# Pre-summed adjacency counts for the in-degree and attention-mask matmuls, with a reordered unit schedule and a new split of the mask columns

A Trainium2 kernel in raw Bass, reviewed for correctness before it was run.

## The reference

~~~python
import numpy as np
import jax
import jax.numpy as jnp
def _softmax(x, axis=-1):
    return jax.nn.softmax(x, axis=axis)
def _gelu(x):
    return jax.nn.gelu(x, approximate=True)
def _silu(x):
    return jax.nn.silu(x)
def _sigmoid(x):
    return jax.nn.sigmoid(x)
def _layernorm(x, axis=-1, eps=1e-05):
    m = jnp.mean(x, axis=axis, keepdims=True)
    v = jnp.var(x, axis=axis, keepdims=True)
    return (x - m) / jnp.sqrt(v + eps)
def _scatter_add(tgt, idx, src, axis=0):
    return tgt.at[idx].add(src)
def _segment_sum(src, seg, n):
    return jax.ops.segment_sum(src, seg, n)
kernel_name = 'mk_gnn_preln_d2_gnn_r32_8db48f'
def setup_inputs(seed: int=0):
    np.random.seed(seed)
    _w = jnp.asarray
    def _rec_inputs():
        import jax
        import jax.numpy as jnp
        _gk = jax.random.key(seed)
        x = -6.415e-05 + 1 * jax.random.normal(jax.random.fold_in(_gk, 1), (625, 512), jnp.float32)
        src = jax.random.randint(jax.random.fold_in(_gk, 2), (10000,), 0, 625, jnp.int32)
        dst = jax.random.randint(jax.random.fold_in(_gk, 3), (10000,), 0, 625, jnp.int32)
        _o = jnp.argsort(dst, stable=True)
        src = src[_o]
        dst = dst[_o]
        edge_type_3 = jax.random.randint(jax.random.fold_in(_gk, 13), (10000,), 0, 3, jnp.int32)
        node_type_3 = jax.random.randint(jax.random.fold_in(_gk, 14), (625,), 0, 3, jnp.int32)
        return (x, src, dst, edge_type_3, node_type_3)
    x, src, dst, edge_type_3, node_type_3 = _rec_inputs()
    def _L0_gnn_setup():
        import jax, jax.numpy as jnp
        import numpy as np
        N_NODES = 625
        N_EDGES = 150000
        D_IN = 512
        D_OUT = 512
        N_REL = 3
        N_NT = 3
        key = jax.random.key(seed)
        ks = jax.random.split(key, 8)
        x = jax.random.normal(ks[0], (N_NODES, D_IN), dtype=jnp.float32)
        W_rel = jax.random.normal(ks[1], (N_REL, D_IN, D_OUT), dtype=jnp.float32) * 0.02
        b_rel = jnp.zeros((N_REL, D_OUT), dtype=jnp.float32)
        W_self = jax.random.normal(ks[2], (N_NT, D_IN, D_OUT), dtype=jnp.float32) * 0.02
        b_self = jnp.zeros((N_NT, D_OUT), dtype=jnp.float32)
        edge_src = jax.random.randint(ks[3], (N_EDGES,), 0, N_NODES, dtype=jnp.int32)
        edge_dst = jax.random.randint(ks[4], (N_EDGES,), 0, N_NODES, dtype=jnp.int32)
        edge_type = jax.random.randint(ks[5], (N_EDGES,), 0, N_REL, dtype=jnp.int32)
        node_type = jax.random.randint(ks[6], (N_NODES,), 0, N_NT, dtype=jnp.int32)
        return {'x': x, 'W_rel': W_rel, 'b_rel': b_rel, 'W_self': W_self, 'b_self': b_self, 'edge_src': edge_src, 'edge_dst': edge_dst, 'edge_type': edge_type, 'node_type': node_type}
    _L0_gnn_all = _L0_gnn_setup()
    _L0_gnn_in = {k: v for k, v in _L0_gnn_all.items() if k in ('W_rel', 'b_rel', 'W_self', 'b_self')}
    del _L0_gnn_all
    def _L1_gnn_setup():
        import jax, jax.numpy as jnp
        import numpy as np
        from math import sqrt
        N = 50000
        E = 25000
        D_EMB = 512
        DK = 64
        DV = 64
        HEADS = 8
        def _attention_message(Q, K, V, senders, receivers, n_nodes):
            scale = 1.0 / sqrt(Q.shape[-1])
            scores = jnp.einsum('ehd,ehd->eh', Q[receivers], K[senders]) * scale
            smax = jax.ops.segment_max(scores, receivers, num_segments=n_nodes)
            ex = jnp.exp(scores - smax[receivers])
            denom = jax.ops.segment_sum(ex, receivers, num_segments=n_nodes)
            att = ex / denom[receivers]
            out = jax.ops.segment_sum(att[:, :, None] * V[senders], receivers, num_segments=n_nodes)
            return (out, att)
        key = jax.random.key(seed)
        k1, k2, k3, k4 = jax.random.split(key, 4)
        x = jax.random.normal(k1, (N, D_EMB), dtype=jnp.float32)
        edge_index = jax.random.randint(k2, (2, E), 0, N, dtype=jnp.int64)
        out_qkv = (2 * DK + DV) * HEADS
        W_qkv = jax.random.normal(k3, (out_qkv, D_EMB), dtype=jnp.float32) / sqrt(D_EMB)
        b_qkv = jnp.zeros((out_qkv,), dtype=jnp.float32)
        W_ff = jax.random.normal(k4, (D_EMB, DV * HEADS), dtype=jnp.float32) / sqrt(DV * HEADS)
        b_ff = jnp.zeros((D_EMB,), dtype=jnp.float32)
        return {'x': x, 'edge_index': edge_index, 'W_qkv': W_qkv, 'b_qkv': b_qkv, 'W_ff': W_ff, 'b_ff': b_ff}
    _L1_gnn_all = _L1_gnn_setup()
    _L1_gnn_in = {k: v for k, v in _L1_gnn_all.items() if k in ('W_qkv', 'b_qkv', 'W_ff', 'b_ff')}
    del _L1_gnn_all
    return {'x': x, 'src': src, 'dst': dst, 'edge_type_3': edge_type_3, 'node_type_3': node_type_3, 'L0_gnn_W_rel': _L0_gnn_in['W_rel'], 'L0_gnn_b_rel': _L0_gnn_in['b_rel'], 'L0_gnn_W_self': _L0_gnn_in['W_self'], 'L0_gnn_b_self': _L0_gnn_in['b_self'], 'L1_gnn_W_qkv': _L1_gnn_in['W_qkv'], 'L1_gnn_b_qkv': _L1_gnn_in['b_qkv'], 'L1_gnn_W_ff': _L1_gnn_in['W_ff'], 'L1_gnn_b_ff': _L1_gnn_in['b_ff']}
def reference(x, src, dst, edge_type_3, node_type_3, L0_gnn_W_rel, L0_gnn_b_rel, L0_gnn_W_self, L0_gnn_b_self, L1_gnn_W_qkv, L1_gnn_b_qkv, L1_gnn_W_ff, L1_gnn_b_ff):
    import jax
    import jax.numpy as jnp
    def _L0_gnn_ref(x, W_rel, b_rel, W_self, b_self, edge_src, edge_dst, edge_type, node_type):
        import jax, jax.numpy as jnp
        import numpy as np
        N_NODES = 625
        N_EDGES = 150000
        D_IN = 512
        D_OUT = 512
        N_REL = 3
        N_NT = 3
        xr = jnp.einsum('nd,rde->rne', x, W_rel)
        msg = xr[edge_type, edge_src] + b_rel[edge_type]
        agg = jax.ops.segment_sum(msg, edge_dst, num_segments=N_NODES)
        xs = jnp.einsum('nd,tde->tne', x, W_self)
        h_self = xs[node_type, jnp.arange(N_NODES)] + b_self[node_type]
        return jax.nn.relu(h_self + agg)
    def _L1_gnn_ref(x, edge_index, W_qkv, b_qkv, W_ff, b_ff):
        import jax, jax.numpy as jnp
        import numpy as np
        from math import sqrt
        N = 50000
        E = 25000
        D_EMB = 512
        DK = 64
        DV = 64
        HEADS = 8
        def _attention_message(Q, K, V, senders, receivers, n_nodes):
            scale = 1.0 / sqrt(Q.shape[-1])
            scores = jnp.einsum('ehd,ehd->eh', Q[receivers], K[senders]) * scale
            smax = jax.ops.segment_max(scores, receivers, num_segments=n_nodes)
            ex = jnp.exp(scores - smax[receivers])
            denom = jax.ops.segment_sum(ex, receivers, num_segments=n_nodes)
            att = ex / denom[receivers]
            out = jax.ops.segment_sum(att[:, :, None] * V[senders], receivers, num_segments=n_nodes)
            return (out, att)
        n_nodes = x.shape[0]
        qkv = x @ W_qkv.T + b_qkv
        Q, K, V = jnp.split(qkv, [DK * HEADS, 2 * DK * HEADS], axis=-1)
        Q = Q.reshape(n_nodes, HEADS, DK)
        K = K.reshape(n_nodes, HEADS, DK)
        V = V.reshape(n_nodes, HEADS, DV)
        senders, receivers = (edge_index[0], edge_index[1])
        msg, _ = _attention_message(Q, K, V, senders, receivers, n_nodes)
        out = msg.reshape(n_nodes, HEADS * DV) @ W_ff.T + b_ff
        return out
    edge_index = jnp.stack([src, dst])
    h = jnp.maximum(_layernorm(x, axis=-1), 0.0)
    x = x + _L0_gnn_ref(h, L0_gnn_W_rel, L0_gnn_b_rel, L0_gnn_W_self, L0_gnn_b_self, src, dst, edge_type_3, node_type_3)
    h = jnp.maximum(_layernorm(x, axis=-1), 0.0)
    x = x + _L1_gnn_ref(h, edge_index, L1_gnn_W_qkv, L1_gnn_b_qkv, L1_gnn_W_ff, L1_gnn_b_ff)
    return x
_drawn_inputs = setup_inputs
def setup_inputs(seed=0):
    import zlib
    import numpy as np
    out = dict(_drawn_inputs(seed))
    spreads = {'L0_gnn_b_rel': (0.0, 0.1),
     'L0_gnn_b_self': (0.0, 0.1),
     'L1_gnn_b_qkv': (0.0, 0.1),
     'L1_gnn_b_ff': (0.0, 0.1)}
    factors = {}
    for name, (base, spread) in spreads.items():
        noise = np.random.default_rng([zlib.crc32(name.encode()), seed]).standard_normal(out[name].shape)
        drawn = base * np.exp(spread * noise) if base else spread * noise
        out[name] = jnp.asarray(drawn.astype(out[name].dtype))
    for name, factor in factors.items():
        out[name] = (out[name] * factor).astype(out[name].dtype)
    return out
~~~

## The kernel before

This version passed the check below.

Parts that the change does not touch are left out, as marked.

~~~python
from contextlib import ExitStack
import concourse.bass as bass
from concourse import mybir
F32 = mybir.dt.float32
F32R = mybir.dt.float32r
F16 = mybir.dt.float16
F8 = mybir.dt.float8e4
U32 = mybir.dt.uint32
I32 = mybir.dt.int32
ALU = mybir.AluOpType
ACT = mybir.ActivationFunctionType
AX = mybir.AxisListType
P = 128
BIG = 1.0e30
EPS = 1e-5
EXACT16 = 2048
def gnn_kernel(nc, x_d, src_d, dst_d, etype_d, ntype_d, wrel_d, brel_d, wself_d, bself_d,
               wqkv_d, bqkv_d, wff_d, bff_d, out_d):
    N, D = x_d.shape
    E = src_d.shape[0]
    R = wrel_d.shape[0]
    T = wself_d.shape[0]
    DK = 64
    H = D // DK
    KD = D // P
    NT = -(-N // P)
    NP = NT * P
    LAST = N - (NT - 1) * P
    EVEN = LAST // 16 * 16
    EL = 125
    EC = E // EL
    WIN = 32
    NW = NP // WIN
    G, F = 6, 1
    PIPE_FROM, PIPE_OVER = 8, 11
    HALF = NP // 2
    SORTED = NT + T - 1
    SP = SORTED * P
    KEYS = NT * R * WIN
    SCALE = float(DK) ** -0.5
    BG = 32
    BROWS = 2 * BG + R + T
    NS, NPR = 3, 6
    assert (N, D, E, R, T) == (625, 512, 10000, 3, 3) and EC * EL == E
    with ExitStack() as ctx:
        def sb(name, shape, dt):
            return ctx.enter_context(nc.sbuf_tensor(name, shape, dt))
        def sem(name):
            return ctx.enter_context(nc.semaphore(name))
# ... lines 50 to 88 left out
        Z_BYTES = 2 * KD * NP * 4
        W_BYTES = 2 * KD * D * 4
        RAW_BYTES = KD * D * 4
        ctx.enter_context(nc.sbuf_tensor("arena", [P, 167936 // 4], F32))
# ... lines 93 to 112 left out
        further_key = place("further_key", o_r4 + 53632, [P, F, KEYS], F16)
        further_row = place("further_row", o_r4 + 54592, [P, F, P], F16)
        iota = place("iota", o_r4 + 54848, [P, KEYS], F16)
        picked = place("picked", o_r4 + 55808, [P, 2, NW * G], F32)
        picked_row = place("picked_row", o_r4 + 61504, [P, NW * G], F16)
        pick = place("pick", o_r4 + 56768, [EC, NW, G], F32)
        pick_iota = place("pick_iota", o_r4 + 57248, [EC, NW, G], F32)
        tiles_i = place("tiles_i", o_r4 + 57728, [EC, 2, EL], I32)
        mcount = place("mcount", o_r4 + 39040, [P, 2, 512], F32)
        edges_f = place("edges_f", o_r4 + 58752, [EC, 3, EL], F32)
        below = place("below", o_r4 + 60256, [P, P], F32)
        ones = place("ones", o_r4 + 60768, [P, P], F32)
        tile_iota = place("tile_iota", o_r4 + 61280, [P, 8], F32)
        full = place("full", o_r4 + 61312, [P, NT], F32)
        above = place("above", o_r4 + 61344, [P, T, NT], F32)
        place_f = place("place_f", o_r4 + 61408, [P, NT, T], F32)
        place_n = place("place_n", o_r4 + 61472, [P, NT], F32)
        zero_rows = place("zero_rows", o_ss, [P, D], F32)
        mlog = place("mlog", o_r4 + 43136, [P, 2, 512], F32)
        self_sum = place("self_sum", o_ss, [P, NT, D], F32)
        in0 = place("in0", o_z0, [P, NT, D], F32)
        wqkvT = place("wqkvT", o_r4, [P, 2, KD, 3 * D], F32R)
        wffT = place("wffT", o_r4 + 49152, [P, 2, KD, D], F32R)
        q_st = place("q_st", o_z0, [P, H, NP], F32R)
        k_hi = place("k_hi", o_z0 + 20480, [P, H, NP], F32R)
        k_lo = place("k_lo", o_z0 + 40960, [P, H, NP], F32R)
        v_sb = place("v_sb", o_z0 + 61440, [P, NT, D], F32)
        qk_f = place("qk_f", o_ss, [P, 2, NP], F32)
        s_sb = place("s_sb", o_r4, [P, NS, NP], F32)
        p_sb = place("p_sb", o_r4 + 7680, [P, NPR, NP], F32)
        pT = place("pT", o_z1, [P, NT * H, P], F32)
        msg_f = place("msg_f", o_r4 + 23040, [P, KD, P], F32)
        r_sb = place("r_sb", o_r4 + 25088, [P, KD, P], F32)
        msgT = place("msgT", o_r4 + 27136, [P, 2, 2, KD, P], F32R)
        sorted_d = nc.dram_tensor("sorted_rows", [SP, D], F32, kind="Internal").ap()
        self_d = nc.dram_tensor("self_rows", [SP, D], F32, kind="Internal").ap()
        banks = ctx.enter_context(nc.psum_tensor("banks", [P, 8, 512], F32))
# ... lines 150 to 180 left out
        s_self = sem("s_self")
        s_var = sem("s_var")
        s_factor = sem("s_factor")
        s_std = sem("s_std")
        s_y0 = sem("s_y0")
        s_y = sem("s_y")
        s_h16hi = sem("s_h16hi")
        s_whi = sem("s_whi")
        s_wlo = sem("s_wlo")
        s_unit = sem("s_unit")
        s_uhi = sem("s_uhi")
        s_ufree = sem("s_ufree")
        s_gemm = sem("s_gemm")
        s_acc = sem("s_acc")
        s_mc = sem("s_mc")
        s_ln = sem("s_ln")
        s_h16lo = sem("s_h16lo")
        s_mask = sem("s_mask")
        s_qk = sem("s_qk")
        s_qhi = sem("s_qhi")
        s_kcp = sem("s_kcp")
        s_kcl = sem("s_kcl")
        s_kcd = sem("s_kcd")
        s_sc = sem("s_sc")
        s_smax = sem("s_smax")
# ... lines 206 to 210 left out
        s_norm = sem("s_norm")
        s_rb = sem("s_rb")
        s_rsb = sem("s_rsb")
        s_msg = sem("s_msg")
        s_mhi = sem("s_mhi")
        s_mlo = sem("s_mlo")
        s_ff = sem("s_ff")
        s_xb = sem("s_xb")
        s_fin = sem("s_fin")
        s_out = [sem("s_out0"), sem("s_out1")]
        def z_units(r):
            return [("z", r, dt, half) for dt in range(KD) for half in range(2)]
        schedule = [("cnt", 0, 0), ("cnt", 1, 0)] + z_units(0) + z_units(1)
        for it in range(NT):
            schedule += [("gemm", 0, it), ("m", it, 0), ("m", it, 1)]
        schedule += z_units(2)
        wt_units = [("wt", g, kt) for g in range(3) for kt in range(KD)]
        for it in range(NT):
            schedule += [("gemm", 1, it)] + wt_units[3 * it:3 * it + 3]
        schedule += [("wt", 3, 0), ("wt", 3, 1)]
        for it in range(NT):
            schedule += [("gemm", 2, it), ("sum", it)]
            if it >= 2:
                schedule.append(("h2T", it - 2, 0))
            schedule.append(("ln", it))
            if it == 0:
                schedule += [("wt", 3, 2), ("wt", 3, 3)]
        schedule += [("v", 0, 0), ("v", 1, 0), ("h2T", 3, 0), ("v", 2, 0), ("h2T", 4, 0), ("v", 3, 0), ("v", 4, 0)]
        schedule += [("k", a, half) for a in range(KD) for half in range(2)]
        schedule += [("q", a, half) for a in range(KD) for half in range(2)]
        ring = [u for u in schedule if u[0] not in ("gemm", "sum", "ln")]
        number = {u: n for n, u in enumerate(ring)}
        def bank(u):
            return banks[:, 5 + number[u] % 3, :]
        pipe_side = {w: [] for w in range(NW)}
        pipe_side[PIPE_FROM] += [("turn", 0), ("turn", 1)]
        for t in range(SORTED):
            pipe_side[PIPE_FROM + t * PIPE_OVER // SORTED] += [("self", t)] + [("turn", t + 2)] * (t + 2 < SORTED)
        pipe = [u for w in range(NW) for u in pipe_side[w]]
        pipe_no = {u: n for n, u in enumerate(pipe)}
        def pipe_bank(u):
            return banks[:, 2 + pipe_no[u] % 3, :]
        act_units = [u for u in ring if u[0] in ("z", "wt", "h2T", "q", "k")]
        act_done = {u: n + 1 for n, u in enumerate(act_units)}
        m_units = [u for u in ring if u[0] == "m"]
        def m_cols(part):
            return (0, 4 * P) if part == 0 else (4 * P, P)
        TURN, PV, RB, FF, FF_STEP = 3.2, 2.8, 10.8, 2.2, 0.3
        placed = []
        for n in range(NT * H):
            placed += [(n, "score", n), (n + 0.1, "smax", n), (n + 0.7, "exp", n)]
        turn_at = [TURN + 4 * f / NT for f in range(NT * NT * H // 4)]
        for f, at in enumerate(turn_at):
            placed += [(at, "turn", f), (at + 0.1, "fill", f)]
        pv_at = [turn_at[((2 * n + 2) * NT - 1) // 4] + PV for n in range(NT * KD)]
        placed += [(at, "pv", n) for n, at in enumerate(pv_at)]
        for it in range(NT):
            msg_at = max(pv_at[(it + 1) * KD - 1], it * H + RB) + 0.1
            placed += [((it + 1) * H, "norm", it), (it * H + RB, "rb", it)]
# ... lines 270 to 273 left out
        KCOPY = [(a, hh) for a in range(KD) for hh in range(2)]
        KCOPY_DVE = [(a, 1) for a in range(KD - 2, KD)]
        KCOPY_POOL = [c for c in KCOPY if c not in KCOPY_DVE]
        def split_count(n):
            return 4 * min(n, KD) + 2 * max(n - KD, 0)
        WINDOW_CHUNKS, PICK, PICKED, BOUNDS, EDGE_KEYS, MASKS, BIASES = 3, 6, 7, 10, 11, 14, 16
        BIASES_IN = 9 * 16
        FILLS = 25
# ... lines 282 to 284 left out
        def _(sp):
# ... lines 286 to 319 left out
            for it in range(NT):
                rows = P if it < NT - 1 else EVEN
                sp.wait_ge(s_fin, it + 1)
                sp.dma_start(out_d[it * P:it * P + rows, :], ybuf[0:rows, it % 2, :]).then_inc(s_out[it % 2], 16)
            it = NT - 1
            sp.dma_start(out_d[it * P + EVEN:N, :], ybuf[EVEN:LAST, it % 2, :]).then_inc(s_out[it % 2], 16)
# ... lines 326 to 328 left out
        def _(pool):
            nc.gpsimd.memset(ntype_i[:], 0).then_inc(s_fill, 1)
            nc.gpsimd.memset(xs[:, NT - 1, :], 0.0).then_inc(s_fill, 1)
            nc.gpsimd.memset(ident[:], 0.0).then_inc(s_fill, 1)
            pool.wait_ge(s_fill, 3)
            nc.gpsimd.affine_select(out=ident[:], in_=ident[:], compare_op=ALU.not_equal, fill=1.0, base=0,
                                    pattern=[[-1, P]], channel_multiplier=1).then_inc(s_fill, 1)
# ... lines 336 to 346 left out
            nc.gpsimd.memset(edge_keys[:], 0.0).then_inc(s_fill, 1)
            pool.wait_ge(s_fill, 4)
            nc.gpsimd.tensor_copy(ident16[:], ident[:]).then_inc(s_fill, 1)
            nc.gpsimd.memset(zero_rows[:], 0.0).then_inc(s_fill, 1)
            nc.gpsimd.memset(ones[:], 1.0).then_inc(s_fill, 1)
# ... lines 352 to 354 left out
            nc.gpsimd.iota(full[:], [[P, NT]], base=0, channel_multiplier=0,
                           allow_small_or_imprecise_dtypes=True).then_inc(s_fill, 1)
            pool.wait_ge(s_fill, 17)
            nc.gpsimd.memset(full[:, 0:1], -1.0).then_inc(s_fill, 1)
            nc.gpsimd.affine_select(out=below[:], in_=ones[:], compare_op=ALU.is_gt, fill=0.0, base=0,
                                    pattern=[[1, P]], channel_multiplier=-1).then_inc(s_fill, 1)
            nc.gpsimd.memset(sel6[:], 0.0).then_inc(s_fill, 1)
            nc.gpsimd.memset(mask6[:], 0.0).then_inc(s_fill, 1)
            nc.gpsimd.memset(eps_c[:], EPS).then_inc(s_fill, 1)
            pool.wait_ge(s_fill, 20)
            for r in range(R):
                nc.gpsimd.memset(sel6[:, r, r:BROWS:BG], 1.0).then_inc(s_fill, 1)
            def weights_lo(q, kt):
                pool.wait_ge(s_whi, q + 1)
                nc.gpsimd.tensor_tensor(w_hl[q % 2][:, 1, kt], raw[q % 2][:, kt],
                                        w_hl[q % 2][:, 0, kt].bitcast(F32), ALU.subtract).then_inc(s_wlo, 1)
            pool.wait_ge(s_place, 1)
            pool.wait_ge(s_zero, 16)
            for it in range(NT):
                pool.wait_ge(s_y0, it + 1)
                nc.gpsimd.indirect_dma_start(sorted_d, bass.IndirectOffsetOnAxis(ap=place_u[:, it:it + 1], axis=0),
                                             in0[:, it, :], None).then_inc(s_scat, 16)
            for it in range(NT):
                pool.wait_ge(s_h16hi, it + 1)
                nc.gpsimd.tensor_tensor(h16[:, 1, it, :], in0[:, it, :], h16[:, 0, it, :], ALU.subtract
                                        ).then_inc(s_h16lo, 1)
            for kt in range(KD):
                weights_lo(0, kt)
            pool.wait_ge(s_kept, 16 * SORTED)
            for it in range(NT):
                nc.gpsimd.indirect_dma_start(self_sum[:, it, :], None, self_d,
# ... lines 386 to 389 left out
            for n, u in enumerate(m_units):
                _, it, part = u
                c0, cn = m_cols(part)
                pool.wait_ge(s_ln, n + 1)
                pool.wait_ge(s_ufree, number[u] + 1)
                nc.gpsimd.tensor_tensor(mask_add[:, it, c0:c0 + cn], mask_add[:, it, c0:c0 + cn],
                                        mlog[:, n % 2, 0:cn], ALU.subtract).then_inc(s_mask, 1)
            for kt in range(KD):
                weights_lo(2, kt)
            for it in range(NT):
                pool.wait_ge(s_bias, BIASES_IN)
                pool.wait_ge(s_y, it + 1)
                nc.gpsimd.tensor_tensor(xs[:, it, :], xs[:, it, :], bff_rows[:], ALU.add).then_inc(s_xb, 1)
            pool.wait_ge(s_xb, NT)
            for n, (a, hh) in enumerate(KCOPY_POOL):
                pool.wait_ge(s_qk, split_count(a + 1))
                if n:
                    pool.wait_ge(s_kcl, n)
                me, other = 64 * hh, 64 - 64 * hh
                nc.gpsimd.tensor_copy(k_lo[other:other + 64, 2 * a + hh, :],
                                      k_lo[me:me + 64, 2 * a + hh, :].bitcast(F32)).then_inc(s_kcl, 1)
            pool.wait_ge(s_kcl, len(KCOPY_POOL))
            for n in range(NT * KD):
                it, a = divmod(n, KD)
                pool.wait_ge(s_mhi, n + 1)
                nc.gpsimd.tensor_tensor(msgT[:, it % 2, 1, a], msg_f[:, a], msgT[:, it % 2, 0, a].bitcast(F32),
                                        ALU.subtract).then_inc(s_mlo, 1)
        @block.scalar
        def _(act):
# ... lines 419 to 426 left out
            for g in range(3):
                act.dma_start(b_raw[g * BG:g * BG + R, :], brel_d).then_inc(s_bias, 16)
                act.dma_start(b_raw[g * BG + R:g * BG + R + T, :], bself_d).then_inc(s_bias, 16)
            def weights_hi(q):
                act.wait_ge(s_raw[q % 2], 16 * (q // 2 + 1))
                if q < 2:
                    act.wait_ge(s_pipe, len(pipe))
                else:
                    act.wait_ge(s_gemm, q - 1)
# ... lines 436 to 440 left out
            def store_window(w):
                act.wait_ge(s_slot, G * (w + 1))
                nc.scalar.activation(adjT[:, :, :, w * WIN:(w + 1) * WIN],
                                     banks[:, w % 2, 0:NT * R * WIN].rearrange("p (t r i) -> p t r i", t=NT, r=R),
                                     ACT.Copy).then_inc(s_adj, 1)
            act.wait_ge(s_fill, FILLS)
            nc.scalar.activation(warm[:, 0:1], eps_c[:], ACT.Sqrt)
            act.wait_ge(s_x, 48)
# ... lines 449 to 463 left out
            def unit_part(u):
# ... lines 465 to 480 left out
                elif kind == "wt":
                    _, g, kt = u
                    if u == ("wt", 0, 0):
                        act.wait_ge(s_mask, len(m_units))
                    to = wqkvT[:, 0, kt, g * D:(g + 1) * D] if g < 3 else wffT[:, 0, kt, :]
                    ins = nc.scalar.activation(to, bank(u), ACT.Copy)
# ... lines 487 to 520 left out
            for u in schedule:
                if u in (("z", 1, 0, 0), ("z", 2, 0, 0)):
                    weights_hi(u[1])
                if u[0] == "m":
# ... lines 525 to 531 left out
                    continue
                if u[0] == "ln":
                    it = u[1]
                    standard_deviation(1, it, it + 1, 2 + it)
                    act.wait_ge(s_factor, 2 + it)
                    if it >= 2:
                        act.wait_ge(s_unit, number[("h2T", it - 2, 0)] + 1)
                    nc.scalar.activation(ybuf[:, it % 2, :], xs[:, it, :], ACT.Identity, bias=shift[:, 1, it:it + 1],
                                         scale=rstd[:, 1, it, 1:2]).then_inc(s_y, 1)
                    if it == NT - 1:
                        nc.scalar.activation(warm[:, 1:2], eps_c[:], ACT.Exp)
                    continue
                if u[0] in ("gemm", "sum"):
                    continue
                unit_part(u)
                if u[0] == "k" and u[2] == 1:
                    a = u[1]
                    for hh in range(2):
                        me, other = 64 * hh, 64 - 64 * hh
                        act.wait_ge(s_qk, 4 * a + hh + 1)
                        nc.scalar.activation(k_hi[other:other + 64, 2 * a + hh, :],
                                             k_hi[me:me + 64, 2 * a + hh, :].bitcast(F32), ACT.Copy
                                             ).then_inc(s_kcp, 1)
                if u[0] == "q" and u[2] == 1:
                    a = u[1]
                    act.wait_ge(s_uhi, act_done[u])
# ... lines 558 to 591 left out
        def _(dve):
# ... lines 593 to 627 left out
            nc.vector.scalar_tensor_tensor(out=edges_f[:, 0, :], in0=tiles_i[:, 0, :], scalar=-float(P),
                                           in1=edges_i[:, 0, :], op0=ALU.mult, op1=ALU.add).then_inc(s_keys, 1)
            nc.vector.tensor_scalar(edges_f[:, 1, :], edges_f[:, 1, :], 1.0, None, ALU.add).then_inc(s_keys, 1)
            dve.wait_ge(s_prep, 2)
            nc.vector.tensor_tensor(pick[:], pick_iota[:],
# ... lines 633 to 681 left out
            def masks():
                dve.wait_ge(s_fill, FILLS)
                dve.wait_ge(s_type, 1 + T)
                for g in range(3):
# ... lines 686 to 712 left out
            def all_groups():
                with dve.If(widest > G):
                    dve.wait_ge(s_adj, NW)
                    for w in range(NW):
                        lo = dve.value_load(bounds[0:1, 0, w:w + 1], min_val=0, max_val=EC)
# ... lines 718 to 726 left out
                        counts = banks[:, w % 2, 0:KEYS].rearrange("p (t r i) -> p t r i", t=NT, r=R)
                        nc.vector.tensor_copy(adjT[:, :, :, w * WIN:(w + 1) * WIN], counts).then_inc(s_copied, 1)
                        dve.wait_ge(s_copied, w + 1)
                        nc.vector.tensor_tensor(
                            adjT_res[:, :, :, w * WIN:(w + 1) * WIN], counts, adjT[:, :, :, w * WIN:(w + 1) * WIN],
                            ALU.subtract, saturate=False).then_inc(s_stored, 1)
                nc.vector.engine_nop().then_inc(s_whole, 1)
            def unit_part(u):
                kind = u[0]
# ... lines 736 to 745 left out
                elif kind == "cnt":
# ... lines 747 to 750 left out
                    nc.vector.tensor_tensor(cnt6[lo_rows, cols], b[lo_rows, 0:HALF],
                                            cnt6[lo_rows, cols].bitcast(F32), ALU.subtract).then_inc(s_ufree, 1)
                elif kind == "z":
                    _, r, dt, half = u
# ... lines 755 to 763 left out
                elif kind == "m":
# ... lines 765 to 771 left out
                    nc.vector.tensor_scalar(mask_add[:, it, c0:c0 + cn], b[:, 0:cn], 0.0, BIG,
                                            ALU.is_equal, ALU.mult).then_inc(s_ufree, 1)
                elif kind == "v":
                    jt = u[1]
                    dve.wait_ge(s_bias, BIASES_IN)
                    nc.vector.tensor_tensor(v_sb[:, jt, :], b, bv_rows[:], ALU.add).then_inc(s_ufree, 1)
                elif kind == "q":
                    nc.vector.engine_nop().then_inc(s_ufree, 1)
# ... lines 780 to 821 left out
            ins.then_inc(s_var, 1)
            dve.wait_ge(s_fill, FILLS)
            sorted_places()
            dve.wait_ge(s_std, 1)
# ... lines 826 to 832 left out
            for w in range(NW):
# ... lines 834 to 842 left out
                if w == 10:
                    dve.wait_ge(s_bhi, 1)
                    nc.vector.tensor_tensor(bhl[BG:BG + R + T, :], b_raw[BG:BG + R + T, :],
                                            bhl[BG:BG + R + T, :].bitcast(F32), ALU.subtract).then_inc(s_blo, 1)
            all_groups()
            for u in schedule:
                if u[0] == "sum":
                    it = u[1]
                    dve.wait_ge(s_self, 16 * NT)
                    dve.wait_ge(s_acc, it + 1)
                    chain(nc.vector.tensor_tensor(self_sum[:, it, :], banks[:, it, :], self_sum[:, it, :],
                                                  ALU.add))
                    chain(nc.vector.scalar_tensor_tensor(out=xs[:, it, :], in0=self_sum[:, it, :], scalar=0.0,
                                                         in1=xs[:, it, :], op0=ALU.max, op1=ALU.add))
                    statistics(1, it).then_inc(s_var, 1)
                elif u[0] == "ln":
                    it = u[1]
                    dve.wait_ge(s_std, 2 + it)
                    factors(1, it, it + 1)
                elif u[0] != "gemm":
                    unit_part(u)
            for step in attention:
                kind, n = step
                if kind == "smax":
                    it, h = divmod(n, H)
                    dve.wait_ge(s_sc, n + 1)
                    dve.wait_ge(s_mask, 2 * (it + 1))
                    if n >= NS:
                        dve.wait_ge(s_exp, n - NS + 1)
                    c = 2 * (n % 2)
                    nc.vector.tensor_tensor_reduce(
                        s_sb[:, n % NS, :].rearrange("p (a j) -> p a j", a=2), banks[:, c:c + 2, 0:HALF],
                        mask_add[:, it, :].rearrange("p (a j) -> p a j", a=2), 1.0, 3.0e38, ALU.add, ALU.min,
                        neg_max[:, it, h:h + 1]).then_inc(s_smax, 1)
                    if n == 1:
                        split_q(KD - 1)
                elif kind == "fill" and n % 2 == 1:
                    dve.wait_ge(s_tr, n + 1)
                    if 4 * n + 3 >= NT * H:
# ... lines 882 to 893 left out
                elif kind == "msg":
# ... lines 895 to 900 left out
                    nc.vector.tensor_tensor(msg_f[:, a], banks[:, 4, a * P:(a + 1) * P], r_sb[:, a],
                                            ALU.mult).then_inc(s_msg, 1)
                elif kind == "out":
                    dve.wait_ge(s_ff, n + 1)
# ... lines 905 to 910 left out
        def _(pe):
            mm = nc.tensor.matmul
            PASSES = ((0, 0), (0, 1), (1, 0))
# ... lines 914 to 920 left out
            mm(banks[0:EC, 3, 64:64 + NW], win_c[:, 2:3].broadcast_to([NW, EC]), ident[0:NW, 0:NW], start=True,
               stop=True, skip_group_check=True).then_inc(s_prep, 1)
            pe.wait_ge(s_keys, PICK)
            for k in range(2):
# ... lines 925 to 935 left out
            pe.wait_ge(s_keys, PICKED)
            nc.tensor.transpose(banks[:, 4, 400:400 + NT], ntype_f[:], ident[0:NT, 0:NT]).then_inc(s_prep, 1)
            pe.sem_inc(s_taken, F)
            filled = pe.alloc_register(name="filled_pe")
            pe.reg_mov(filled, F)
            def first_chunks(w):
                if w >= 2:
                    pe.wait_ge(s_adj, w - 1)
                for k in range(G):
                    pe.wait_ge(s_hot, w * G + k + 1)
                    mm(banks[:, w % 2, 0:KEYS], row_hot[:, w % 2, k, :], key_hot[:, w % 2, k, :],
                       start=(k == 0), stop=True, skip_group_check=True).then_inc(s_slot, 1)
            first_chunks(0)
            pe.wait_ge(s_type, 1 + T)
            pe.wait_ge(s_fill, FILLS)
            mm(banks[:, 4, 420:420 + NT * T], below[:], type_mask[:].rearrange("p n t -> p (n t)"), start=True,
               stop=True, skip_group_check=True)
# ... lines 953 to 957 left out
            def all_chunks():
                with pe.If(widest > G):
                    pe.wait_ge(s_adj, NW)
                    for w in range(NW):
                        count = pe.value_load(bounds[0:1, 2, w:w + 1], min_val=1, max_val=EC)
# ... lines 963 to 966 left out
                        with pe.Fori(0, count, F):
                            pe.wait_ge(s_further, pe.snap(filled, min_val=1, max_val=1 << 20))
                            pe.reg_add(filled, filled, F)
                            for k in range(F):
                                mm(banks[:, w % 2, 0:KEYS], further_row[:, k, :], further_key[:, k, :],
                                   start=False, stop=True, skip_group_check=True).then_inc(s_taken, 1)
                        mm(banks[:, w % 2, 500:501], ident16[:], ident16[:, 0:1], start=False, stop=True,
                           skip_group_check=True).then_inc(s_again, 1)
            def pipe_unit(u):
                kind, t = u
# ... lines 977 to 979 left out
                if kind == "turn":
                    pe.wait_ge(s_hs[0 if t < 2 else 1], 16)
                    for kt in range(KD):
                        ins = nc.tensor.transpose(pipe_bank(u)[:, kt * P:(kt + 1) * P], hs[:, t, kt * P:(kt + 1) * P],
# ... lines 984 to 996 left out
            def unit(u):
                kind = u[0]
                take_bank(u)
                b = bank(u)
                if kind == "h2T":
                    it = u[1]
                    pe.wait_ge(s_y, it + 1)
                    rows = ybuf[:, it % 2, :]
                    for kt in range(KD):
                        ins = nc.tensor.transpose(b[:, kt * P:(kt + 1) * P], rows[:, kt * P:(kt + 1) * P], ident[:])
                elif kind == "cnt":
                    half = u[1]
                    cols = slice(half * HALF, (half + 1) * HALF)
                    if half == 0:
                        pe.wait_ge(s_adj, NW)
                        pe.wait_ge(s_whole, 1)
                        pe.wait_ge(s_keys, MASKS)
                        pe.wait_ge(s_fill, FILLS)
                    for it in range(NT):
                        a, z = max(it * P, half * HALF), min((it + 1) * P, (half + 1) * HALF)
                        if a < z:
                            mm(b[0:BROWS, a - half * HALF:z - half * HALF], mask6[:, it, :],
                               ident16[:, a - it * P:z - it * P], start=(a == half * HALF), stop=False,
                               skip_group_check=True)
                    with pe.If(widest > EXACT16 // EL):
                        for r in range(R):
                            for jt in range(NT):
                                mm(b[0:BROWS, 0:HALF], sel6[:, r, :], adjT_res[:, jt, r, cols], start=False,
                                   stop=False, skip_group_check=True)
                    for r in range(R):
                        for jt in range(NT):
                            ins = mm(b[0:BROWS, 0:HALF], sel6[:, r, :], adjT[:, jt, r, cols], start=False,
                                     stop=(r == R - 1 and jt == NT - 1), skip_group_check=True)
                elif kind == "z":
                    _, r, dt, half = u
                    cols = slice(half * HALF, (half + 1) * HALF)
                    if (r, dt, half) == (0, 0, 0):
                        pe.wait_ge(s_h16lo, NT)
                    feats = slice(dt * P, (dt + 1) * P)
                    pairs = [(p, jt) for jt in range(NT) for p in range(2)]
                    def add(adj, pick, start, stop):
                        for n, (p, jt) in enumerate(pick):
                            ins = mm(b[:, 0:HALF], h16[:, p, jt, feats], adj[:, jt, r, cols],
                                     start=(start and n == 0), stop=(stop and n == len(pick) - 1),
                                     skip_group_check=True)
                        return ins
                    add(adjT, pairs[:-1], True, False)
                    with pe.If(widest > EXACT16 // EL):
                        add(adjT_res, pairs, False, False)
                    ins = add(adjT, pairs[-1:], False, True)
                elif kind == "m":
                    _, it, part = u
                    tiles = range(4) if part == 0 else range(4, NT)
                    items = [(r, jt) for jt in tiles for r in range(R)]
                    def add(adj, pick, start, stop):
                        for n, (r, jt) in enumerate(pick):
                            rows = (jt - tiles[0]) * P
                            ins = mm(b[:, rows:rows + P], adj[:, jt, r, it * P:(it + 1) * P], ident16[:],
                                     start=(start and n == 0), stop=(stop and n == len(pick) - 1),
                                     skip_group_check=True)
                        return ins
                    add(adjT, items[:-1], True, False)
                    with pe.If(widest > EXACT16 // EL):
                        add(adjT_res, items, False, False)
                    ins = add(adjT, items[-1:], False, True)
                elif kind == "wt":
                    _, g, kt = u
                    q = R + g
                    pe.wait_ge(s_raw[q % 2], 16 * (q // 2 + 1))
                    for o in range(4):
                        ins = nc.tensor.transpose(b[:, o * P:(o + 1) * P], raw[q % 2][:, o, kt * P:(kt + 1) * P],
                                                  ident[:])
                elif kind in ("q", "k"):
                    _, a, half = u
                    o = (0 if kind == "q" else D) + a * P
                    if u == ("k", 0, 0):
                        pe.wait_ge(s_ufree, number[("h2T", NT - 1, 0)] + 1)
                    n = 0
                    for kt in range(KD):
                        for pw, ph in PASSES:
                            ins = mm(b[:, 0:HALF], wqkvT[:, pw, kt, o:o + P],
                                     h2T[:, ph, kt, half * HALF:(half + 1) * HALF],
                                     start=(n == 0), stop=(n == 3 * KD - 1))
# ... lines 1080 to 1083 left out
                ins.then_inc(s_unit, 1)
            def gemm(to, lhs, it, weights, c0, cn, start=True):
                n = 0
                for kt in range(KD):
# ... lines 1088 to 1092 left out
            for w in range(NW):
# ... lines 1094 to 1098 left out
                    widest = pe.value_load(bounds[0:1, 2, NW:NW + 1], min_val=1, max_val=EC)
                    _, offsets = nc.values_load_multi_w_load_instructions(
                        tile_off_i[0:1, 0:SORTED], engines=(pe.engine,), min_val=0, max_val=(T - 1) * KD * D,
                        skip_runtime_bounds_check_because="the vector engine worked them out")
                for u in pipe_side[w]:
                    pipe_unit(u)
                if w == 6:
                    pe.wait_ge(s_bias, BIASES_IN)
                    nc.tensor.transpose(banks[:, 5, 0:3 * KD], bqkv_r[:], ident[0:3 * KD, 0:3 * KD]
                                        ).then_inc(s_prep, 1)
            all_chunks()
            for u in schedule:
                if u[0] in ("sum", "ln"):
                    continue
                if u[0] != "gemm":
                    unit(u)
                    continue
                _, r, it = u
                if it == 0:
                    pe.wait_ge(s_wlo, KD * (r + 1))
                    pe.wait_ge(s_ufree, number[("z", r, KD - 1, 1)] + 1)
                if r == 0:
                    if it == 0:
                        pe.wait_ge(s_blo, 1)
                    mm(banks[:, it, :], cnt6[:, it * P:(it + 1) * P], bhl[:], start=True, stop=False,
                       skip_group_check=True)
                ins = gemm(banks[:, it, :], zT[r % 2], it, w_hl[r % 2], 0, D, start=False)
                if r == R - 1:
                    ins.then_inc(s_acc, 1)
                elif it == NT - 1:
                    ins.then_inc(s_gemm, 1)
            for step in attention:
                kind, n = step
                if kind == "score":
# ... lines 1133 to 1136 left out
                    if n == 0:
                        pe.wait_ge(s_kcp, 2 * KD)
                        pe.wait_ge(s_kcl, len(KCOPY_POOL))
                        pe.wait_ge(s_kcd, len(KCOPY_DVE))
                    if n >= 2:
                        pe.wait_ge(s_smax, n - 1)
# ... lines 1143 to 1148 left out
                elif kind == "turn":
                    pe.wait_ge(s_exp, (4 * n + 3) // NT + 1)
                    if n == 0:
                        pe.wait_ge(s_ufree, len(ring))
                    if n >= 2:
                        pe.wait_ge(s_pta if n % 2 == 0 else s_ptd, n // 2)
                    for i in range(4):
                        h, jt = divmod(4 * n + i, NT)
# ... lines 1157 to 1200 left out
INPUTS = ["x", "src", "dst", "edge_type_3", "node_type_3", "L0_gnn_W_rel", "L0_gnn_b_rel", "L0_gnn_W_self",
          "L0_gnn_b_self", "L1_gnn_W_qkv", "L1_gnn_b_qkv", "L1_gnn_W_ff", "L1_gnn_b_ff"]
def kernel(**inputs):
# ... lines 1204 to 1208 left out
    for name in INPUTS:
        a = np.ascontiguousarray(inputs[name])
        arrays[f"in_{name}_dram"] = a
        args.append(nc.dram_tensor(f"in_{name}_dram", a.shape, mybir.dt.from_np(a.dtype), kind="ExternalInput").ap())
    shape = inputs["x"].shape
    args.append(nc.dram_tensor("out_0_dram", shape, F32, kind="ExternalOutput").ap())
# ... lines 1215 to 1218 left out
~~~

## The change

The in-degree units and the mask units used to feed every (relation, source tile) block of `adjT` through the PE. The vector engine now adds the blocks up beforehand. `col_sum` sums over source tiles for `cnt`, and `rel_sum` sums over relations for `m`, so far fewer matmuls are needed. The `z` units of relation 0 move ahead of `cnt` so that the `col_sum` additions hide behind them. When counts may exceed fp16's exact range, a guarded branch subtracts the rounded sum through `less6`/`less16` and adds the exact parts.

~~~diff
--- before.py
+++ after.py
@@ -127,8 +127,12 @@
         above = place("above", o_r4 + 61344, [P, T, NT], F32)
         place_f = place("place_f", o_r4 + 61408, [P, NT, T], F32)
         place_n = place("place_n", o_r4 + 61472, [P, NT], F32)
         zero_rows = place("zero_rows", o_ss, [P, D], F32)
+        col_sum = place("col_sum", o_r4 + 47232, [P, R, NP], F16)
+        rel_sum = place("rel_sum", o_r4 + 51072, [P, NT, NP], F16)
+        less6 = place("less6", o_r4 + 61760, [P, R, BROWS], F16)
+        less16 = place("less16", o_r4 + 62208, [P, P], F16)
         mlog = place("mlog", o_r4 + 43136, [P, 2, 512], F32)
         self_sum = place("self_sum", o_ss, [P, NT, D], F32)
         in0 = place("in0", o_z0, [P, NT, D], F32)
         wqkvT = place("wqkvT", o_r4, [P, 2, KD, 3 * D], F32R)
@@ -189,8 +193,9 @@
         s_wlo = sem("s_wlo")
         s_unit = sem("s_unit")
         s_uhi = sem("s_uhi")
         s_ufree = sem("s_ufree")
+        s_add = sem("s_add")
         s_gemm = sem("s_gemm")
         s_acc = sem("s_acc")
         s_mc = sem("s_mc")
         s_ln = sem("s_ln")
@@ -219,9 +224,14 @@
         s_fin = sem("s_fin")
         s_out = [sem("s_out0"), sem("s_out1")]
         def z_units(r):
             return [("z", r, dt, half) for dt in range(KD) for half in range(2)]
-        schedule = [("cnt", 0, 0), ("cnt", 1, 0)] + z_units(0) + z_units(1)
+        schedule = []
+        for n, u in enumerate(z_units(0)):
+            schedule += [u] + [("add", n)] * (n < NT - 1)
+        schedule += [("cnt", 0, 0), ("cnt", 1, 0)]
+        for n, u in enumerate(z_units(1)):
+            schedule += [u] + [("add", NT - 1 + n)] * (n < R - 1)
         for it in range(NT):
             schedule += [("gemm", 0, it), ("m", it, 0), ("m", it, 1)]
         schedule += z_units(2)
         wt_units = [("wt", g, kt) for g in range(3) for kt in range(KD)]
@@ -237,9 +247,9 @@
                 schedule += [("wt", 3, 2), ("wt", 3, 3)]
         schedule += [("v", 0, 0), ("v", 1, 0), ("h2T", 3, 0), ("v", 2, 0), ("h2T", 4, 0), ("v", 3, 0), ("v", 4, 0)]
         schedule += [("k", a, half) for a in range(KD) for half in range(2)]
         schedule += [("q", a, half) for a in range(KD) for half in range(2)]
-        ring = [u for u in schedule if u[0] not in ("gemm", "sum", "ln")]
+        ring = [u for u in schedule if u[0] not in ("gemm", "sum", "ln", "add")]
         number = {u: n for n, u in enumerate(ring)}
         def bank(u):
             return banks[:, 5 + number[u] % 3, :]
         pipe_side = {w: [] for w in range(NW)}
@@ -253,9 +263,9 @@
         act_units = [u for u in ring if u[0] in ("z", "wt", "h2T", "q", "k")]
         act_done = {u: n + 1 for n, u in enumerate(act_units)}
         m_units = [u for u in ring if u[0] == "m"]
         def m_cols(part):
-            return (0, 4 * P) if part == 0 else (4 * P, P)
+            return (0, 3 * P) if part == 0 else (3 * P, 2 * P)
         TURN, PV, RB, FF, FF_STEP = 3.2, 2.8, 10.8, 2.2, 0.3
         placed = []
         for n in range(NT * H):
             placed += [(n, "score", n), (n + 0.1, "smax", n), (n + 0.7, "exp", n)]
@@ -363,8 +373,13 @@
             nc.gpsimd.memset(eps_c[:], EPS).then_inc(s_fill, 1)
             pool.wait_ge(s_fill, 20)
             for r in range(R):
                 nc.gpsimd.memset(sel6[:, r, r:BROWS:BG], 1.0).then_inc(s_fill, 1)
+            nc.gpsimd.memset(less6[:], 0.0).then_inc(s_fill, 1)
+            nc.gpsimd.tensor_scalar(less16[:], ident[:], -1.0, None, ALU.mult).then_inc(s_fill, 1)
+            pool.wait_ge(s_fill, FILLS + 1)
+            for r in range(R):
+                nc.gpsimd.memset(less6[:, r, r:BROWS:BG], -1.0).then_inc(s_fill, 1)
             def weights_lo(q, kt):
                 pool.wait_ge(s_whi, q + 1)
                 nc.gpsimd.tensor_tensor(w_hl[q % 2][:, 1, kt], raw[q % 2][:, kt],
                                         w_hl[q % 2][:, 0, kt].bitcast(F32), ALU.subtract).then_inc(s_wlo, 1)
@@ -540,9 +555,9 @@
                                          scale=rstd[:, 1, it, 1:2]).then_inc(s_y, 1)
                     if it == NT - 1:
                         nc.scalar.activation(warm[:, 1:2], eps_c[:], ACT.Exp)
                     continue
-                if u[0] in ("gemm", "sum"):
+                if u[0] in ("gemm", "sum", "add"):
                     continue
                 unit_part(u)
                 if u[0] == "k" and u[2] == 1:
                     a = u[1]
@@ -858,8 +873,21 @@
                 elif u[0] == "ln":
                     it = u[1]
                     dve.wait_ge(s_std, 2 + it)
                     factors(1, it, it + 1)
+                elif u[0] == "add":
+                    n = u[1]
+                    if n < NT - 1:
+                        into, one, two = col_sum[:], col_sum[:] if n else adjT[:, 0], adjT[:, n + 1]
+                        if n:
+                            dve.wait_ge(s_add, n)
+                    else:
+                        into, two = rel_sum[:], adjT[:, :, n - NT + 2, :]
+                        one = adjT[:, :, 0, :] if n == NT - 1 else rel_sum[:]
+                        dve.wait_ge(s_add, n)
+                    if n == 0:
+                        dve.wait_ge(s_adj, NW)
+                    nc.vector.tensor_tensor(into, one, two, ALU.add).then_inc(s_add, 1)
                 elif u[0] != "gemm":
                     unit_part(u)
             for step in attention:
                 kind, n = step
@@ -1007,31 +1035,34 @@
                 elif kind == "cnt":
                     half = u[1]
                     cols = slice(half * HALF, (half + 1) * HALF)
                     if half == 0:
-                        pe.wait_ge(s_adj, NW)
-                        pe.wait_ge(s_whole, 1)
                         pe.wait_ge(s_keys, MASKS)
-                        pe.wait_ge(s_fill, FILLS)
+                        pe.wait_ge(s_fill, FILLS + 2 + R)
+                        pe.wait_ge(s_add, NT - 1)
                     for it in range(NT):
                         a, z = max(it * P, half * HALF), min((it + 1) * P, (half + 1) * HALF)
                         if a < z:
                             mm(b[0:BROWS, a - half * HALF:z - half * HALF], mask6[:, it, :],
                                ident16[:, a - it * P:z - it * P], start=(a == half * HALF), stop=False,
                                skip_group_check=True)
                     with pe.If(widest > EXACT16 // EL):
                         for r in range(R):
+                            mm(b[0:BROWS, 0:HALF], less6[:, r, :], col_sum[:, r, cols], start=False, stop=False,
+                               skip_group_check=True)
                             for jt in range(NT):
-                                mm(b[0:BROWS, 0:HALF], sel6[:, r, :], adjT_res[:, jt, r, cols], start=False,
-                                   stop=False, skip_group_check=True)
+                                for adj in (adjT, adjT_res):
+                                    mm(b[0:BROWS, 0:HALF], sel6[:, r, :], adj[:, jt, r, cols], start=False,
+                                       stop=False, skip_group_check=True)
                     for r in range(R):
-                        for jt in range(NT):
-                            ins = mm(b[0:BROWS, 0:HALF], sel6[:, r, :], adjT[:, jt, r, cols], start=False,
-                                     stop=(r == R - 1 and jt == NT - 1), skip_group_check=True)
+                        ins = mm(b[0:BROWS, 0:HALF], sel6[:, r, :], col_sum[:, r, cols], start=False,
+                                 stop=(r == R - 1), skip_group_check=True)
                 elif kind == "z":
                     _, r, dt, half = u
                     cols = slice(half * HALF, (half + 1) * HALF)
                     if (r, dt, half) == (0, 0, 0):
+                        pe.wait_ge(s_adj, NW)
+                        pe.wait_ge(s_whole, 1)
                         pe.wait_ge(s_h16lo, NT)
                     feats = slice(dt * P, (dt + 1) * P)
                     pairs = [(p, jt) for jt in range(NT) for p in range(2)]
                     def add(adj, pick, start, stop):
@@ -1045,21 +1076,23 @@
                         add(adjT_res, pairs, False, False)
                     ins = add(adjT, pairs[-1:], False, True)
                 elif kind == "m":
                     _, it, part = u
-                    tiles = range(4) if part == 0 else range(4, NT)
-                    items = [(r, jt) for jt in tiles for r in range(R)]
-                    def add(adj, pick, start, stop):
-                        for n, (r, jt) in enumerate(pick):
-                            rows = (jt - tiles[0]) * P
-                            ins = mm(b[:, rows:rows + P], adj[:, jt, r, it * P:(it + 1) * P], ident16[:],
-                                     start=(start and n == 0), stop=(stop and n == len(pick) - 1),
-                                     skip_group_check=True)
-                        return ins
-                    add(adjT, items[:-1], True, False)
+                    tiles = range(3) if part == 0 else range(3, NT)
+                    if u == ("m", 0, 0):
+                        pe.wait_ge(s_add, NT + R - 2)
+                    def flip(n, counts, sign, start=False, stop=False):
+                        return mm(b[:, n * P:(n + 1) * P], counts[:, it * P:(it + 1) * P], sign[:], start=start,
+                                  stop=stop, skip_group_check=True)
+                    for n, jt in enumerate(tiles[:-1]):
+                        flip(n, rel_sum[:, jt], ident16, start=(n == 0))
                     with pe.If(widest > EXACT16 // EL):
-                        add(adjT_res, items, False, False)
-                    ins = add(adjT, items[-1:], False, True)
+                        for n, jt in enumerate(tiles):
+                            flip(n, rel_sum[:, jt], less16)
+                            for r in range(R):
+                                flip(n, adjT[:, jt, r], ident16)
+                                flip(n, adjT_res[:, jt, r], ident16)
+                    ins = flip(len(tiles) - 1, rel_sum[:, tiles[-1]], ident16, stop=True)
                 elif kind == "wt":
                     _, g, kt = u
                     q = R + g
                     pe.wait_ge(s_raw[q % 2], 16 * (q // 2 + 1))
@@ -1107,9 +1140,9 @@
                     nc.tensor.transpose(banks[:, 5, 0:3 * KD], bqkv_r[:], ident[0:3 * KD, 0:3 * KD]
                                         ).then_inc(s_prep, 1)
             all_chunks()
             for u in schedule:
-                if u[0] in ("sum", "ln"):
+                if u[0] in ("sum", "ln", "add"):
                     continue
                 if u[0] != "gemm":
                     unit(u)
                     continue
~~~

## The check

The check is the build for the chip, then a run in the instruction-level simulator with its race detector on. The run must end, and the outputs must be finite and agree with the reference within bounds. The ways it can end:

A. it passes
B. a data race: two accesses to the same memory (SBUF, PSUM or DRAM) that nothing orders, a PSUM bank conflict among them
C. a semaphore race: a wait that different increments can meet, or an increment or clear that is not ordered with a wait and can change what the wait sees
D. deadlock or hang: instructions wait on each other for ever, whether the build finds the cycle, the simulator stops, or the run times out
E. NaN or inf turns up in an output or on the way
F. wrong values: finite, but they differ from the reference by more than the check allows
G. a read of memory that was never written or still holds another tile's data, or an access out of bounds
H. the build refuses the kernel: no space, an operand or instruction that the hardware rules do not allow, or a check of the builder such as low-precision accumulation
I. the chip stops the program with an error

## The review, before the run

**Arena space.**
- `col_sum` is 3·640·2 = 3840 bytes, 47232 to 51072. `rel_sum` is 5·640·2 = 6400 bytes, 51072 to 57472.
- `mlog` ends at 43136 + 4096 = 47232, so it only touches `col_sum`.
- `less6` (420 bytes at 61760) starts after `picked_row` (61504 + 240 = 61744). `less16` ends at 62464, inside the `wffT` span that runs to 65536.
- The sums lie over `further_key`, `further_row`, `iota`, `picked`, `pick` and part of `pick_iota`. They apparently also lie over the one-hot buffers, since 39040 + 11520 + 3072 = 53632.

**Old users of that space.** Add 0 waits `dve.wait_ge(s_adj, NW)`. Each `s_adj` follows `act.wait_ge(s_slot, G * (w + 1))`, so the PE has finished its one-hot reads. `iota` and `picked` are consumed before `s_hot`, which lies on the same chain. The optional `all_groups` pass precedes the adds on the DVE.

**Later users of that space.** `wqkvT` and `wffT` overwrite the sums. ACT waits `s_mask, len(m_units)` before its first `wt`. That follows Pool's `s_ufree` wait, the DVE's `m` work and the PE's `s_unit`. The Pool writes of `less6`/`less16` are ordered too, because PE `cnt` waits for fill 30 and later signals through `s_unit`.

**`s_fill`.** The total was 25. `less6` is 26, `less16` is 27, and three memsets make 30 = `FILLS + 2 + R`. `pool.wait_ge(s_fill, FILLS + 1)` covers the clearing of `less6`, in the same style as the existing wait for 20.

**`s_add`.** Adds 0 to 3 build `col_sum` and adds 4 and 5 build `rel_sum`, six in all.
- Each dependent add waits for its predecessor.
- `cnt` waits 4 and `m` waits 6 = `NT + R - 2`.
- For n = 4 and 5 the index `n - NT + 2` gives relations 1 and 2.
- Adds 0 to 3 follow the first four `z` units on the DVE, and adds 4 and 5 follow the first two of `z(1)`. None needs a PE unit behind the matching wait, so there is no cycle.

**Moved waits.** `s_adj` and `s_whole` now stand in `z(0,0,0)`, the first ring unit. The bank 5 hand-over after the bias transpose therefore keeps the same guard. `cnt` still waits `s_keys, MASKS` for `mask6`.

**Ring numbers.** `z(0)` is 0–7, `cnt` is 8–9 and `z(1)` is 10–17. `add` is removed from `ring` and skipped on ACT and PE. Units and waits use the `number` dictionary, so they renumber together.

**Least trusted place: `cnt6` before `gemm(0,0)`.** The wait `number[("z", r, KD - 1, 1)] + 1` was 10 and covered `cnt`. It is now 8 and does not; `cnt6` needs `s_ufree` ≥ 10. The PE issues `z(1)` first, however. Unit 17 shares its bank with unit 14, so `take_bank` must already have waited for 15. The body of `take_bank` is not shown, but three-bank reuse requires this wait.

**Mask columns.** `m_cols` gives (0, 384) and (384, 256), matching `range(3)` and `range(3, NT)`. The shown Pool and DVE consumers use `c0`/`cn`, and 384 fits the 512-wide buffers. Every column read is written.

**PSUM flags.** Only the first `flip` in a unit has `start`. The Trainium skill, "PSUM — Partial Sum Buffer", says that clears the bank's bits, so later first writes overwrite. The previous version relied on the same behaviour. In the rare branch the last block first receives the negative sum, the exact terms add on, and the final `flip` restores the rounded sum.

**Numerics.** Without the branch, `widest` ≤ 16 bounds a window at 2000 edges. Every partial sum is then an integer below 2048, exact in fp16. The `sel6` matmul and the transpose by `ident16` accumulate in fp32.

**Operands.** The adds are fp16 `tensor_tensor` on equal shapes, starting at partition 0. `adjT` is written for all 20 windows, so no uninitialised bytes enter. In-place updates of `col_sum` and `rel_sum` use identical patterns. The Pool `tensor_scalar` is an ordinary SBUF operation.

Chances: A 87%, B 4%, C 1%, D 2%, E 1%, F 2%, G 1%, H 2%, I 0%.

Forecast: A

## The result

The version passed the check. It also gave the right result on a Trainium2 chip.

## Which parts matter

Each of these was run through the same check:

- the change without its part at lines 257 to 367 (from `return (0, 4 * P) if part == 0 else (4 * P, P)`) of the kernel before: deadlocked ("DeadlockException: Deadlock detected! / simulate(): machine quiescent with 9 timeline(s) still parked — deadlock: /   core 0 I-139: parked on SemWait { wait: SyncWait { sync_type: semaphore, id: 143, ant_name: Some("s_wlo"), wait_mode: sem_ge_imm, wait_value: Some(12), wait_reg: None }, receive_overhead_ns: 0 }")
- the change without its part at lines 1011 to 1029 (from `pe.wait_ge(s_adj, NW)`) of the kernel before: passed the check

## Why

**Fill count.** This is the place where a run decides. `FILLS` is 25. Pool then adds the clearing of `less6` (26), `less16` (27) and three strided memsets (30). The in-degree unit waits `pe.wait_ge(s_fill, FILLS + 2 + R)`, also 30.

One run left out the part at lines 257 to 367, which holds the new `m_cols` and the five Pool instructions. The count then ends at 25, and the run deadlocked. In code order, the PE takes the eight `z(0)` units and then `cnt`, where it needs 30. Everything later on the PE, `gemm` and `m` included, stands behind that wait.

Pool's order is setup, then the mask loop, then `weights_lo(2, kt)`. The mask loop's `pool.wait_ge(s_ufree, number[u] + 1)` needs DVE `m` units, which come after `cnt` in the schedule. So Pool stops in that loop, and the third group of four `s_wlo` increments, those that reach 12, is never issued. The printed wait on `s_wlo` at 12 is therefore downstream. No cycle is needed, because the increments simply do not exist.

The message names no engine. The PE's own wait for 12 stands after `cnt`, so the parked instruction probably belongs to lines left out above. That run also reverted `m_cols`. What the old column split alone would do with `range(3)` is not run.

**The sums.** Each dependent add waits for the one before it: `dve.wait_ge(s_add, n)`. The Trainium skill, "VectorE: DVE Perf Modes", says that back-to-back DVE instructions do not make a read after write safe, so the waits are a sound guard; other DVE units stand between the adds here, and no run left the waits out. `pe.wait_ge(s_add, NT - 1)` is 4, the last `col_sum` add. `pe.wait_ge(s_add, NT + R - 2)` is 6, the last `rel_sum` add. Adds 0 to 3 follow `z(0)` units and adds 4 and 5 follow `z(1)` units, all ahead of the waits they feed. Whether the matmuls would stay ordered with the DVE writes without these two PE waits, through bank waits on `s_ufree` counts that come after the adds in DVE order, is not run.

**The in-degree body.** The run without the part at lines 1011 to 1029 restores the old `cnt` waits and body, which reads `adjT` directly, and it passed. So the new `cnt` body is not needed for a right result, and the schedule with `z(0)` first works with either body. The complete change passed too, so `col_sum` serves as well as the five blocks within the check's bounds.

**Reused arena.** `col_sum` and `rel_sum` fill 47232 to 57472. `dve.wait_ge(s_adj, NW)` holds the first add until the last window is stored, after the PE has read the one-hot operands. Later, ACT's `act.wait_ge(s_mask, len(m_units))` holds the first `wqkvT` write until all masks are done.

**`cnt6` before the first `gemm`.** The explicit wait fell from 10 to 8, while the second `cnt` unit brings `s_ufree` to 10. The PE issues `z(1)` in between. With three banks in rotation, unit 17 can start only after unit 14 is freed, which is a count of 15. `take_bank` is not shown, but the race detector raised nothing.

**Not settled.** The branch `widest > EXACT16 // EL` needs more than 16 chunks of 125 edges in a window. With 10000 edges over 625 random nodes, a 32-node window expects about 512 edges, so the branch was very likely not taken. The values in `less6` and `less16` and the subtract-and-restore matmuls are then not run. The rare path of `m` also rests on reading alone.

## On a chip

This version also gave the right result on a Trainium2 chip, so the ordinary path is settled there for the inputs that were run. Inputs with more than 16 chunks in a window remain open on simulator and chip alike; this rests on the count in the code, and no run of that branch is shown.

## The review in hindsight

The forecast was right. Two steps decided it: counting `s_fill` to "30 = `FILLS + 2 + R`", and placing all six adds ahead of the waits that need them. The deadlock with the Pool writes left out confirms that the first count was the one to make, because 25 increments cannot meet a wait for 30.

The review also saw that the wait before `gemm(0,0)` no longer covers `cnt`. It closed the gap through the three-bank rotation instead of assuming that the old wait still held, and it said that the body of `take_bank` was not shown.

One real gap is that it worked through the rare branch's arithmetic without saying that the check's inputs would hardly reach it. An average of 16 edges per node and 32 nodes per window gives about 512 edges, far below the 2000 that 16 chunks allow. The pass therefore says almost nothing about `less6` and `less16` as values.

## What to carry to other kernels

When a change raises a semaphore threshold, count the increments behind it one by one; here the same wait without the five new Pool instructions hung the program, and the wait that was printed concerned a different semaphore. When units are moved in a schedule, recheck every wait that took its number from a unit's place, because it can cover fewer units than before. On the Vector engine, give each read of the previous instruction's output its own wait, because the Trainium skill's page "VectorE: DVE Perf Modes" reports stale reads where two consecutive instructions have no semaphore between them.
